# A change to a kernel

A Trainium2 kernel in Tile for eight cores. Each change is traced through the code before it is run; then its result is given, and at the end why.

## The inputs

From the reference program:

~~~python
kernel_name = 'mk_vit_tower_d1_tok_img1024_r4_765c38'
~~~

The reference program's inputs, by name, type and shape, before any split over the cores:

~~~text
x: bfloat16 [16, 3, 96, 96]
L0_tok_W: bfloat16 [256, 768]
L0_tok_b: bfloat16 [256]
L0_tok_class_token: bfloat16 [1, 1, 256]
L0_tok_pos_embedding: bfloat16 [1, 37, 256]
L0_attn_Wq: bfloat16 [256, 1024]
L0_attn_bq: bfloat16 [1024]
L0_attn_Wk: bfloat16 [256, 1024]
L0_attn_bk: bfloat16 [1024]
L0_attn_Wv: bfloat16 [256, 1024]
L0_attn_bv: bfloat16 [1024]
L0_attn_Wo: bfloat16 [1024, 256]
L0_attn_bo: bfloat16 [256]
L0_ffn_router_w: bfloat16 [256, 8]
L0_ffn_router_b: bfloat16 [8]
L0_ffn_w1: bfloat16 [8, 256, 1024]
L0_ffn_b1: bfloat16 [8, 1024]
L0_ffn_w2: bfloat16 [8, 1024, 256]
L0_ffn_b2: bfloat16 [8, 256]
~~~

## The kernel

This version passes the check below.

~~~python
from contextlib import ExitStack
import numpy as np
import ml_dtypes
import concourse.bass as bass
from concourse import mybir
from concourse.masks import make_identity
BF = mybir.dt.bfloat16
F32 = mybir.dt.float32
AF = mybir.ActivationFunctionType
ALU = mybir.AluOpType
AX = mybir.AxisListType
ET = mybir.EngineType
ALL = ("core_a", "core_b", "hbm")
GROUPS = [list(range(8))]
T = 74
N = 37
CAP = 93
BIG = 512.0
C_SEL, C_TRI, C_IOTA, C_NI = 0, 128, 202, 298
C_END = 384
BANK = {2: 2, 0: 3, 4: 4, 1: 5, 3: 6, 5: 7}
def input_shard_spec():
    return {
        "x": (ALL, None, None, None),
        "L0_ffn_w1": (ALL, None, None),
        "L0_ffn_b1": (ALL, None),
        "L0_ffn_w2": (ALL, None, None),
        "L0_ffn_b2": (ALL, None),
    }
def _consts():
    c = np.zeros((128, C_END), np.float32)
    for n in range(T):
        i = n % N
        c[i, C_SEL + n] = 1.0
        c[37 if i == 0 else 38, C_SEL + n] = 1.0
    a = np.arange(T)
    c[:T, C_TRI:C_TRI + T] = (a[:, None] < a[None, :]) - BIG * np.eye(T)
    c[:, C_IOTA:C_IOTA + CAP] = np.arange(CAP)[None, :]
    for j in range(N):
        c[j, C_NI + j] = -1.0
        c[64 + j, C_NI + N + j] = -1.0
    return c.astype(ml_dtypes.bfloat16)
def kernel(tc, ins, outs):
    nc = tc.nc
    ins = {k: v[tuple(slice(None) for _ in v.shape)] for k, v in ins.items()}
    out = outs[0][:, :, :]
    consts = nc.inline_tensor(_consts(), name="cst")
    with (
        tc.sbuf_pool(name="sb", bufs=1) as sb,
        tc.psum_pool(name="pp", bufs=1) as pp,
        nc.allow_low_precision(reason="bf16 operands"),
        tc.manual_schedule(engines={ET.PE, ET.Activation, ET.DVE, ET.Pool, ET.SP}),
    ):
        _body(tc, nc, ins, out, consts, sb, pp)
def _body(tc, nc, ins, out, consts, sb, pp):
    starters = {}
    keep = []
    def st(shape, dt, name):
        return sb.tile(shape, dt, name=name)
    def bank(slot, name, shape=(128, 512), dt=F32):
        keep.append(pp.tile(list(shape), dt, name=name, offset=2048 * BANK[slot], bufs=1))
        return keep[-1]
    def pair(slot, name):
        keep.append(pp.tile([128, 2, 512], F32, name=name, offset=2048 * BANK[slot], bufs=1))
        return keep[-1]
    def mm(o, lhsT, rhs, key):
        p0 = o.base_partition()
        q = tuple(range(p0 // 32, (p0 + o.shape[0] - 1) // 32 + 1))
        d = starters.setdefault(key if isinstance(key, str) else id(key), {})
        first = [x for x in q if x in d]
        assert len(first) in (0, len(q))
        nc.tensor.matmul(o, lhsT, rhs, start=not first, stop=True, skip_group_check=True)
        for x in q:
            d[x] = True
    xs = st([72, 768], BF, "xs")
    xr = st([72, 6, 128], BF, "xr")
    wn = st([128, 2, 768], BF, "wn")
    cst = st([128, C_END], BF, "cst")
    pb = st([128, 256], BF, "pb")
    wq = st([128, 2, 1024], BF, "wq")
    wk = st([128, 2, 1024], BF, "wk")
    wv = st([128, 2, 1024], BF, "wv")
    wo = st([128, 8, 256], BF, "wo")
    w1 = st([128, 2, 1024], BF, "w1")
    w2 = st([128, 8, 256], BF, "w2")
    rw = st([128, 2, 8], BF, "rw")
    bk = st([128, 128], BF, "bk")
    bv = st([128, 1024], BF, "bv")
    bq = st([128, 1024], BF, "bq")
    b1 = st([128, 1024], BF, "b1")
    bs = st([128, 512], BF, "bs")
    rb = st([T, 8], BF, "rb")
    bo, b2 = bs[:, 0:256], bs[:, 256:512]
    def kxm(nm):
        a = ins[nm] if "attn" in nm else ins[nm][0]
        return a.rearrange("(c p) d -> p c d", p=128)
    nc.scalar.preload_act_table_set("natural_log_exp_and_others")
    nc.vector.memset(pb[:], 0.0)
    nc.sync.dma_start(out=xs[:], in_=ins["x"].rearrange("b c (g p) w -> (b c g) (p w)", p=8))
    nc.scalar.dma_start(out=wn[:, 0], in_=ins["L0_tok_W"][0:128, :])
    nc.sync.dma_start(out=wn[:, 1], in_=ins["L0_tok_W"][128:256, :])
    nc.scalar.dma_start(out=cst[:], in_=consts[:, :])
    nc.scalar.dma_start(out=rw[:], in_=ins["L0_ffn_router_w"].rearrange("(c p) d -> p c d", p=128))
    wos = st([128, 256], BF, "wos")
    identt = st([128, 128], BF, "ident")
    make_identity(nc, identt[:])
    nc.gpsimd.dma_start(out=pb[37:38, :], in_=ins["L0_tok_class_token"][0])
    nc.gpsimd.dma_start(out=pb[38:39, :], in_=ins["L0_tok_b"].unsqueeze(0))
    ident = identt[:]
    sel = cst[:, C_SEL:C_SEL + T]
    tri = cst[0:T, C_TRI:C_TRI + T]
    iota = cst[:, C_IOTA:C_IOTA + CAP]
    negI = [cst[b * 64:b * 64 + N, C_NI + b * N:C_NI + b * N + N] for b in range(2)]
    iota2 = st([T, CAP, 2], BF, "iota2")
    hT = st([128, 8, 128], BF, "hT")
    ones = st([128, 256], BF, "ones")
    nc.vector.memset(ones[:], 1.0)
    epsc = st([128, 1], F32, "epsc")
    nc.vector.memset(epsc[:], 1e-5)
    pT = st([128, 6, T], BF, "pT")
    nc.vector.memset(pT[:].rearrange("p k (b t) -> p k b t", b=2)[:, :, :, 0:1], 0.0)
    xnT = st([128, 2, 128], BF, "xnT")
    nc.vector.memset(xnT[:, :, N:64], 0.0)
    nc.vector.memset(bv[:], 0.0)
    nc.vector.memset(bk[:], 0.0)
    nc.vector.memset(bq[:], 0.0)
    fours = st([128, 64], BF, "fours")
    nc.vector.memset(fours[:], BIG / 128)
    c256 = st([128, 128], BF, "c256")
    nc.vector.memset(c256[:], 1.0 / 256)
    nc.vector.memset(bs[:], 0.0)
    pid = nc.vector.partition_id()
    def half(w, nm, hf):
        nc.sync.dma_start(out=w[:, :, hf * 512:hf * 512 + 512], in_=kxm(nm)[:, :, hf * 512:hf * 512 + 512])
    half(wk, "L0_attn_Wk", 0)
    nc.sync.dma_start(out=pb[0:37, :], in_=ins["L0_tok_pos_embedding"][0])
    half(wq, "L0_attn_Wq", 0)
    nc.gpsimd.dma_start(out=bv[0:1, :], in_=ins["L0_attn_bv"].unsqueeze(0))
    nc.gpsimd.dma_start(out=bq[0:1, :], in_=ins["L0_attn_bq"].unsqueeze(0))
    pidp = nc.gpsimd.partition_id()
    nc.gpsimd.dma_start(out=wos[:], in_=ins["L0_attn_Wo"][bass.ds(pidp * 128, 128), :])
    half(wk, "L0_attn_Wk", 1)
    half(wq, "L0_attn_Wq", 1)
    half(wv, "L0_attn_Wv", 0)
    half(wv, "L0_attn_Wv", 1)
    for w, nm, n in ((wo, "L0_attn_Wo", 2), (w1, "L0_ffn_w1", 2), (w2, "L0_ffn_w2", 4)):
        k = w.shape[1] // n
        for j in range(n):
            nc.sync.dma_start(out=w[:, j * k:j * k + k], in_=kxm(nm)[:, j * k:j * k + k])
    nc.gpsimd.dma_start(out=bo[0:1, :], in_=ins["L0_attn_bo"].unsqueeze(0))
    nc.gpsimd.dma_start(out=b2[0:1, :], in_=ins["L0_ffn_b2"])
    nc.gpsimd.dma_start(out=rb[0:T, :], in_=ins["L0_ffn_router_b"].unsqueeze(0).to_broadcast([T, 8]))
    wall = st([128, 8, 16], BF, "wall")
    NP = 4
    W = 256 // NP
    xall = st([T, 8, 256], BF, "xall")
    mall = st([T, 8, 8], BF, "mall")
    oall = [st([CAP, 8, W], BF, f"oall{k}") for k in range(NP)]
    fall = st([T, 8, 256], BF, "fall")
    cm = tc.collective(replica_groups=GROUPS, shared_outs=[wall[:], mall[:], xall[:], fall[:]] + [o[:] for o in oall], sems=4 + NP)
    cc = cm.__enter__()
    sw, s0, s1, s2 = cc.sems[0:4]
    so = cc.sems[4:]
    def warm(o, n, cols=256):
        for _ in range(n):
            nc.tensor.matmul(o[:, 0:cols], ones[:, 0:128], ones[:, 0:cols], start=True, stop=True, skip_group_check=True)
    hps = [pp.tile([128, 512], F32, name=f"h{q}", offset=2048 * q, bufs=1) for q in range(2)]
    hx = [hps[q][0:T, 0:128] for q in range(2)]
    cols = [slice(0, 128), slice(128, 256)]
    warm(bank(5, "w0"), 8)
    for q in range(2):
        warm(hps[q], 1, 128)
    xrv = xr[:].rearrange("r w (p q) -> r w p q", p=8)
    xv = xs[:].rearrange("r (p w q) -> r w p q", p=8, w=6)
    nc.scalar.copy(xrv[:, 4:6], xv[:, 4:6])
    nc.scalar.dma_start(out=bk[0:8, :], in_=ins["L0_attn_bk"].rearrange("(c p) -> c p", p=128))
    for k in range(2):
        nc.vector.tensor_copy(xrv[:, 2 * k:2 * k + 2], xv[:, 2 * k:2 * k + 2])
    wT = st([128, 6, 256], BF, "wT")
    wps = {}
    def wtrans(dh):
        for q in range(2):
            wps[dh, q] = bank(2 + dh * 2 + q, f"wp{dh}{q}", (128, 3, 128), BF)
        for kt in range(6):
            nc.tensor.transpose(wps[dh, kt // 3][:, kt % 3, :], wn[:, dh, kt * 128:kt * 128 + 128], ident)
    def wevac(dh, q, eng):
        eng(wT[:, 3 * q:3 * q + 3, cols[dh]], wps[dh, q][:])
    xT = [bank(q, f"xT{q}", (128, 3, 72), BF) for q in range(2)]
    for gw in range(6):
        nc.tensor.transpose(xT[gw // 3][:, gw % 3, :], xr[:, gw, :], ident[0:72, 0:72])
    for q in range(2):
        for b in range(2):
            for half in range(2):
                o = pT[:].rearrange("p (c hf) t -> p c hf t", hf=2)[:, :, half, b * N + 1:b * N + 37].rearrange("p c (g w) -> p c g w", w=6)[:, :, :, q * 3:q * 3 + 3]
                i = xT[q][:].rearrange("p w (b c g h) -> p b h c g w", b=2, c=3, h=2)[:, b, half]
                (nc.vector.tensor_copy, nc.scalar.copy)[q](o, i)
    wtrans(0)
    wevac(0, 0, nc.scalar.copy)
    nc.vector.memset(b1[:, 0:512], 0.0)
    wevac(0, 1, nc.vector.tensor_copy)
    nc.vector.memset(b1[:, 512:1024], 0.0)
    wtrans(1)
    wevac(1, 0, nc.scalar.copy)
    wevac(1, 1, nc.vector.tensor_copy)
    for q in range(2):
        for kt in range(6):
            mm(hx[q], pT[:, kt, :], wT[:, kt, cols[q]], hps[q])
        mm(hx[q], sel, pb[:, cols[q]], hps[q])
    def stats(tag, lv, stt=None):
        mv = st([T, 2], F32, "mv" + tag)
        rs = st([T, 1], F32, "rs" + tag)
        if stt is None:
            stt = st([T, 2, 6], F32, "stt" + tag)
            for q in range(2):
                nc.vector.bn_stats(stt[:, q], hx[q])
        nc.vector.bn_aggr(mv[:], stt[:])
        nc.scalar.activation(lv, mv[:, 1:2], AF.Ln, bias=epsc[0:T, :])
        if tag == "a":
            nc.scalar.copy(biasT[:], btb[:, 0:16])
        nc.scalar.activation(rs[:], lv, AF.Exp, scale=-0.5)
        return mv, rs
    q_ps = [bank(2, "q0"), bank(4, "q1")]
    v_ps = [bank(3, "v0"), bank(5, "v1")]
    biasT = st([128, 16], F32, "biasT")
    rwf = st([128, 2, 8], F32, "rwf")
    xm = st([T, 256], BF, "xm")
    xn = st([T, 256], BF, "xn")
    for hf in range(2):
        mm(v_ps[hf][0:101, :], ones[:, 0:101], bv[:, hf * 512:hf * 512 + 512], v_ps[hf])
    btb = bank(0, "btb")
    mm(btb[:, 0:8], bk[:], ident[:, 0:8], btb)
    for q in range(2):
        mm(btb[:, 8:16], c256[:], rw[:, q, :], btb)
    for hf in range(2):
        for c4 in range(4):
            c = hf * 4 + c4
            mm(q_ps[hf][:, c4 * T:c4 * T + T], bq[:, c * 128:c * 128 + 128], ones[:, 0:T], q_ps[hf])
    for q in range(2):
        mm(q_ps[q][:, 296:424], wos[:, cols[q]], ident, q_ps[q])
    wh = st([128, 2, 128 + T], BF, "wh")
    hbT = wh[:, :, 128:128 + T]
    mv, rs = stats("a", bank(1, "lva")[0:T, 0:1])
    rwc = st([128, 2, 2, 8], BF, "rwc")
    nc.gpsimd.tensor_tensor(rwf[:], rw[:], biasT[:, 8:16].unsqueeze(1).to_broadcast([128, 2, 8]), op=ALU.subtract)
    nc.gpsimd.tensor_copy(rwc[:, :, 0], rwf[:])
    nc.gpsimd.tensor_tensor(rwc[:, :, 1], rwf[:], rwc[:, :, 0], op=ALU.subtract)
    nc.gpsimd.dma_start(out=b1[0:1, :], in_=ins["L0_ffn_b1"])
    for q in range(2):
        nc.vector.tensor_scalar(xm[:, cols[q]], hx[q], mv[:, 0:1], None, op0=ALU.subtract)
    nc.vector.tensor_scalar(xn[:, cols[0]], xm[:, cols[0]], rs[:], None, op0=ALU.mult)
    nc.vector.tensor_scalar(xn[:, cols[1]], xm[:, cols[1]], rs[:], None, op0=ALU.mult)
    xo = xnT[:].rearrange("p q (b t) -> p q b t", b=2)[:, :, :, 0:N]
    for q in range(2):
        mm(q_ps[q][:, 424:424 + T], xm[:, cols[q]], ident[0:T, 0:T], q_ps[q])
        mm(q_ps[q][:, 424:424 + T], bo[:, cols[q]], ones[:, 0:T], q_ps[q])
    for q in range(2):
        tpq = bank(q, f"tp{q}", (128, T), BF)
        nc.tensor.transpose(tpq[:], xn[:, cols[q]], ident[0:T, 0:T])
        i = tpq[:].rearrange("p (b t) -> p b t", b=2)
        if q == 0:
            nc.scalar.copy(xo[:, q], i)
        else:
            nc.vector.tensor_copy(xo[:, q], i)
    for q in range(2):
        mm(hx[q], ones[:, 0:T], bo[:, cols[q]], hps[q])
    for q in range(2):
        nc.scalar.copy(wh[:, q], q_ps[q][:, 296:424 + T])
    wr_ps = hps[1][:, 496:512]
    wrl = st([128, 16], F32, "wrl")
    wrf = st([128, 8], F32, "wrf")
    wr = st([128, 2, 8], BF, "wr")
    HC = 4 * N
    qT = [st([128, 4 * T + 32], BF, f"qT{hf}") for hf in range(2)]
    for hf in range(2):
        nc.vector.memset(qT[hf][:, 4 * T:], 0.0)
    kT = [st([128, 4 * T], BF, f"kT{hf}") for hf in range(2)]
    v = st([128, 1024], BF, "v")
    aT = st([128, 8, T], BF, "aT")
    MW = (64, 37)
    pt = {}
    k_ps = [None, None]
    def qk(hf, which, lo=0, hi=4):
        w = (wq, wk)[which]
        if which == 1 and lo == 0:
            k_ps[hf] = bank(hf, f"k{hf}")
        ps = (q_ps, k_ps)[which][hf]
        for q in range(2):
            for c4 in range(lo, hi):
                c = hf * 4 + c4
                mm(ps[:, c4 * T:c4 * T + T], w[:, q, c * 128:c * 128 + 128], xo[:, q], ps)
        s = slice(hf * 4 + lo, hf * 4 + hi)
        sT = slice(lo * T, hi * T)
        i = ps[:, lo * T:hi * T]
        if which == 0:
            nc.scalar.copy(qT[hf][:, sT], i)
        else:
            nc.vector.tensor_tensor(kT[hf][:, sT].rearrange("p (c t) -> p c t", t=T), i.rearrange("p (c t) -> p c t", t=T), biasT[:, s].unsqueeze(2).to_broadcast([128, hi - lo, T]), op=ALU.add)
    def vmm(hf, q, eng=None):
        ps = v_ps[hf]
        s = slice(hf * 512, hf * 512 + 512)
        mm(ps[0:101, :], xnT[:, q, 0:101], wv[:, q, s], ps)
        if eng:
            eng(v[0:101, s], ps[0:101, :])
    S_ps = {}
    def scores(hf):
        S = S_ps[hf] = pair((2, 4)[hf], f"s{hf}")
        for which in range(2):
            for c4 in range(4):
                for b in range(2):
                    for par in range(2):
                        r0 = par * 64
                        g = b if which else b ^ par
                        l, r = (kT[hf], qT[hf]) if which else (qT[hf], kT[hf])
                        t0 = c4 * T + b * N
                        mm(S[g * 64:g * 64 + MW[g], par, which * 256 + c4 * N:which * 256 + c4 * N + N], l[r0:r0 + 64, t0:t0 + MW[g]], r[r0:r0 + 64, t0:t0 + N], f"s{hf}{par}")
    ms = {}
    def rowmax(hf):
        m = ms[hf] = st([128, 2, 4], BF, f"m{hf}")
        nc.vector.tensor_reduce(m[0:101], S_ps[hf][0:101, :, 0:HC].rearrange("p a (c j) -> p a c j", j=N), axis=AX.X, op=ALU.max)
    pt = {}
    def probs(hf):
        S = S_ps[hf]
        for c4 in range(4):
            for b in range(2):
                for par in range(2):
                    g = b ^ par
                    mm(S[b * 64:b * 64 + MW[b], par, 256 + c4 * N:256 + c4 * N + N], ms[hf][g * 64:g * 64 + N, par, c4:c4 + 1].to_broadcast([N, MW[b]]), negI[g], f"s{hf}{par}")
        p = pt[hf] = st([128, 2, HC], BF, f"p{hf}")
        nc.scalar.activation(p[0:101], S[0:101, :, 256:256 + HC], AF.Exp)
    o_ps = {}
    l_ps = {}
    ld = {}
    rd = {}
    def sums(hf):
        if hf:
            ld[0] = pair(4, "l1")
            l = l_ps[1] = [ld[0][:, b, 0:HC] for b in range(2)]
        else:
            l = l_ps[0] = [h[:, 128:128 + HC] for h in hps]
        for par in range(2):
            for b in range(2):
                nc.tensor.matmul(l[b][par * 64:par * 64 + 64], ones[b * 64:b * 64 + N, 0:64], pt[hf][b * 64:b * 64 + N, par], start=hf == 1, stop=True, skip_group_check=True)
    def log0(b):
        nc.scalar.activation(l_ps[0][b], l_ps[0][b], AF.Ln)
    def recip0():
        rd[0] = st([128, 2, HC], F32, "rd0")
        for b in range(2):
            nc.scalar.activation(rd[0][:, b], l_ps[0][b], AF.Exp, scale=-1.0)
    halves = [slice(0, HC // 2), slice(HC // 2, HC)]
    def recip1():
        l = ld[0]
        d = [st([128, 2, HC // 2], F32, f"ld{k}")[:] for k in range(2)]
        rd[1] = st([128, 2, HC], F32, "rd1")
        for k in range(2):
            nc.scalar.activation(d[k], l[:, :, halves[k]], AF.Ln)
        for k in range(2):
            nc.scalar.activation(rd[1][:, :, halves[k]], d[k], AF.Exp, scale=-1.0)
    def values(hf):
        o = o_ps[hf] = pair((2, 3)[hf], f"o{hf}")
        for c4 in range(4):
            for b in range(2):
                for par in range(2):
                    hd = (hf * 4 + c4) * 2 + par
                    mm(o[par * 64:par * 64 + 64, b, c4 * N:c4 * N + N], v[b * 64:b * 64 + N, hd * 64:hd * 64 + 64], pt[hf][b * 64:b * 64 + N, par, c4 * N:c4 * N + N], f"o{hf}{b}")
    def norm(hf):
        for s in halves:
            c = slice(hf * 4 + s.start // N, hf * 4 + s.stop // N)
            nc.vector.tensor_tensor(aT[:, c, :].rearrange("p c (b i) -> p b c i", b=2), o_ps[hf][:, :, s].rearrange("p b (c i) -> p b c i", i=N), rd[hf][:, :, s].rearrange("p b (c i) -> p b c i", i=N), op=ALU.mult)
    def vcopy(hf, lo=0, hi=512):
        nc.vector.tensor_copy(v[0:101, hf * 512 + lo:hf * 512 + hi], v_ps[hf][0:101, lo:hi])
    qk(0, 1)
    qk(0, 0)
    qk(1, 1)
    qk(1, 0)
    for q in range(2):
        nc.tensor.matmul(wr_ps, wh[:, q, 0:128], rwc[:, q].rearrange("p k e -> p (k e)"), start=False, stop=True, skip_group_check=True)
    nc.scalar.copy(wrl[:], wr_ps)
    nc.gpsimd.tensor_tensor(wrf[:], wrl[:, 0:8], wrl[:, 8:16], op=ALU.add)
    nc.gpsimd.tensor_copy(wr[:, 0], wrf[:])
    nc.gpsimd.tensor_tensor(wr[:, 1], wrf[:], wr[:, 0], op=ALU.subtract)
    scores(0)
    rowmax(0)
    vmm(0, 0)
    scores(1)
    rowmax(1)
    cc.remote_dma_broadcast_einops(wall[:], wr[:].rearrange("p k e -> p (k e)"), remote_sem=sw, repeat="R p f -> S p R f")
    probs(0)
    vmm(0, 1)
    vcopy(0)
    vmm(1, 0)
    sums(0)
    log0(0)
    probs(1)
    vmm(1, 1)
    vcopy(1)
    log0(1)
    recip0()
    values(0)
    sums(1)
    recip1()
    norm(0)
    values(1)
    def wo_rows(*qc):
        for q, cs in qc:
            for c in cs:
                mm(hx[q], aT[:, c, :], wo[:, c, cols[q]], hps[q])
    lg = bank(4, "lg")
    def wo_lg(cs):
        for k in range(2):
            for c in cs:
                mm(lg[0:T, 0:8], aT[:, c, :], wall[:, c, k * 8:k * 8 + 8], lg)
    wo_rows((0, (0, 1)), (1, (0, 1)))
    wo_rows((0, (2, 3)), (1, (2, 3)))
    norm(1)
    nc.vector.tensor_copy(iota2[:], iota[0:T].unsqueeze(2).to_broadcast([T, CAP, 2]))
    wo_rows((0, (4, 5)), (1, (4,)))
    wo_rows((0, (6, 7)), (1, (5, 6, 7)))
    for q in range(2):
        for k in range(2):
            mm(lg[0:T, 0:8], hbT[:, q, :], rwc[:, q, k, :], lg)
    cc.wait_inc(sw, 16, acquire=[wall[:]])
    wo_lg(range(8))
    xm2 = st([T, 256], BF, "xm2")
    stt = st([T, 2, 6], F32, "sttb")
    for q in range(2):
        nc.vector.bn_stats(stt[:, q], hx[q])
    warm(bank(0, "wx"), 4)
    mv, rs = stats("b", bank(5, "lvb")[0:T, 0:1], stt)
    for q in range(2):
        nc.vector.tensor_scalar(xm2[:, cols[q]], hx[q], mv[:, 0:1], None, op0=ALU.subtract)
    lgt = st([T, 8], F32, "lgt")
    nc.vector.scalar_tensor_tensor(lgt[:], lg[0:T, 0:8], rs[:], rb[:], op0=ALU.mult, op1=ALU.add)
    xb = st([T, 256], BF, "xb")
    xc = [slice(0, 88), slice(88, 256)]
    for q in range(2):
        nc.scalar.activation(xb[:, xc[q]], xm2[:, xc[q]], AF.Copy, scale=rs[:])
    m8 = st([T, 8], F32, "m8")
    nc.vector.max(m8[:], lgt[:])
    mask = st([T, 8], BF, "mask")
    nc.vector.tensor_scalar(mask[:], lgt[:], m8[:, 1:2], None, op0=ALU.is_ge)
    nm = st([T, 1], F32, "nm")
    nc.vector.tensor_scalar(nm[:], m8[:, 0:1], -1.0, None, op0=ALU.mult)
    ge = st([T, 8], F32, "ge")
    gs = st([T, 1], F32, "gs")
    nc.scalar.activation(ge[:], lgt[:], AF.Exp, bias=nm[:], accum_out=gs[:])
    nc.scalar.preload_act_table(AF.Gelu)
    gr = st([T, 1], F32, "gr")
    nc.vector.reciprocal(gr[:], gs[:])
    gw = st([T, 8], F32, "gw")
    nc.vector.tensor_scalar(gw[:], ge[:], gr[:], None, op0=ALU.mult)
    keys = [bank(0, "key0"), bank(2, "key1")]
    kvs = [k[0:T, 0:32] for k in keys]
    fs = [bank(4, "f0"), bank(5, "f1")]
    def fbias(c):
        f = fs[c // 2]
        mm(f[:, (c % 2) * CAP:(c % 2) * CAP + CAP], b1[:, c * 128:c * 128 + 128], ones[:, 0:CAP], f)
    for c in range(4):
        fbias(c)
    for q in range(2):
        mm(kvs[q], ones[:, 0:T], fours[:, 0:32], keys[q])
    hres = st([T, 256], F32, "hres")
    for q in range(2):
        nc.scalar.copy(hres[:, cols[q]], hx[q])
    eo = [hps[k][:, 320:384] for k in range(2)]
    def eo_mm(k, lhsT, rhs):
        nc.tensor.matmul(eo[k], lhsT, rhs[:, k * 64:k * 64 + 64], start=False, stop=True, skip_group_check=True)
    warm(bank(1, "we"), 7)
    Sa = st([T, 3, CAP], BF, "Sa")
    Sd = st([T, 1, CAP], BF, "Sd")
    Sb = st([T, CAP, 2], BF, "Sb")
    Sc = [st([T, CAP], BF, f"Sc{k}") for k in range(2)]
    kb = st([T, 4], F32, "kb")
    kbh = st([T, 2], BF, "kbh")
    SoT = st([CAP, 8, 128], BF, "SoT")
    nc.gpsimd.memset(SoT[:, :, T:128], 0.0)
    nc.gpsimd.memset(hT[:, :, CAP:128], 0.0)
    kall = st([T, 64], F32, "kall")
    ko = st([T, 8], F32, "ko")
    k3 = [kv.rearrange("p (r e) -> p r e", e=8) for kv in kvs]
    def onehot(o, lo, n):
        kk = k3[0][:, lo:lo + n, bass.ds(pid, 1)].to_broadcast([T, n, CAP])
        nc.vector.tensor_tensor(o[:], iota[0:T].unsqueeze(1).to_broadcast([T, n, CAP]), kk, op=ALU.is_equal)
    with ExitStack() as stack:
        stack.push(cm)
        cc.remote_dma_broadcast_einops(xall[:, :, xc[0]], xb[:, xc[0]], remote_sem=s1, repeat="R p f -> S p R f")
        cc.remote_dma_broadcast_einops(mall[:], mask[:], remote_sem=s0, repeat="R p f -> S p R f")
        cc.remote_dma_broadcast_einops(xall[:, :, xc[1]], xb[:, xc[1]], remote_sem=s1, repeat="R p f -> S p R f")
        cc.wait_inc(s0, 16, acquire=[mall[:]])
        mf = mall[:].rearrange("p r e -> p (r e)")
        for q in range(2):
            mm(kvs[q], tri, mf[:, 32 * q:32 * q + 32], keys[q])
            for d in range(1, 4 + 4 * q):
                lo = max(d, 4 * q)
                mm(keys[q][0:T, 8 * lo - 32 * q:32], ones[0:T, 0:T], mf[:, 8 * (lo - d):8 * (4 + 4 * q - d)], keys[q])
        onehot(Sa, 0, 3)
        nc.vector.tensor_copy(kb[:].unsqueeze(2), k3[1][:, :, bass.ds(pid, 1)])
        nc.gpsimd.tensor_scalar(Sc[1][:], iota[0:T, :], kb[:, 3:4], None, op0=ALU.is_equal)
        nc.vector.tensor_copy(kbh[:].unsqueeze(2), k3[1][:, 0:2, bass.ds(pid, 1)])
        onehot(Sd, 3, 1)
        nc.vector.tensor_tensor(Sb[:], iota2[:], kbh[:].unsqueeze(1).to_broadcast([T, CAP, 2]), op=ALU.is_equal)
        nc.vector.tensor_scalar(Sc[0][:], iota[0:T, :], kb[:, 2:3], None, op0=ALU.is_equal)
        St = [Sa[:, 0], Sa[:, 1], Sa[:, 2], Sd[:, 0], Sb[:, :, 0], Sb[:, :, 1], Sc[0][:], Sc[1][:]]
        cc.wait_inc(s1, 32, acquire=[xall[:]])
        for q in range(2):
            nc.vector.tensor_copy(kall[:, 32 * q:32 * q + 32], kvs[q])
        nc.vector.tensor_copy(ko[:].unsqueeze(1), kall[:].rearrange("p (r e) -> p r e", e=8)[:, bass.ds(pid, 1), :])
        warm(bank(3, "wf"), 1)
        xg = [bank(3, "xg0"), bank(1, "xg1")]
        for r in range(8):
            for dc in range(2):
                mm(xg[dc][:, 0:CAP], xall[:, r, dc * 128:dc * 128 + 128], St[r], xg[dc])
        fs += [bank(0, "f2"), bank(2, "f3")]
        for c in range(4, 8):
            fbias(c)
        for k in range(2):
            eo_mm(k, ones[:, 0:128], b2)
        xgT = st([128, 2, CAP], BF, "xgT")
        nc.vector.tensor_copy(xgT[:, 0, :], xg[0][:, 0:CAP])
        nc.scalar.copy(xgT[:, 1, :], xg[1][:, 0:CAP])
        eok = [bank(3, "eo2"), bank(1, "eo3")]
        eo += [e[:, 0:64] for e in eok]
        order = (0, 1, 2, 3)
        for c2 in range(4):
            f = fs[c2]
            for q in range(2):
                for j in range(2):
                    c = c2 * 2 + j
                    mm(f[:, j * CAP:j * CAP + CAP], w1[:, q, c * 128:c * 128 + 128], xgT[:, q, :], f)
            if c2 == 3:
                for k in range(2):
                    mm(eo[2 + k], ones[:, 0:128], b2[:, 128 + k * 64:192 + k * 64], eok[k])
            nc.scalar.activation(hT[:, c2 * 2:c2 * 2 + 2, 0:CAP], f[:, 0:2 * CAP].rearrange("p (c t) -> p c t", c=2), AF.Gelu)
        So = st([T, 8, CAP], BF, "So")
        for e in range(8):
            nc.vector.tensor_scalar(So[:, e, :], iota[0:T, :], ko[:, e:e + 1], gw[:, e:e + 1], op0=ALU.is_equal, op1=ALU.mult)
        sp = bank(4, "sot", (128, 8, T), BF)
        eb = st([CAP, 256], BF, "eb")
        for k, j in ((0, 0), (1, 0), (2, 0), (3, 0), (0, 1), (1, 1), (0, 2), (1, 2), (2, 1), (0, 3), (1, 3), (2, 2), (2, 3), (3, 1), (3, 2), (3, 3)):
            for c in (2 * j, 2 * j + 1):
                eo_mm(k, hT[:, c, :], w2[:, c, :])
            if j == 3:
                (nc.vector.tensor_copy, nc.scalar.copy)[k % 2](eb[:, k * 64:k * 64 + 64], eo[k][0:CAP])
        for e in range(8):
            nc.tensor.transpose(sp[0:CAP, e, :], So[:, e, :], ident[0:T, 0:T])
        nc.vector.tensor_copy(SoT[:, :, 0:T], sp[0:CAP])
        for n in range(NP):
            cc.remote_dma_broadcast_einops(oall[n][:], eb[:, n * W:n * W + W], remote_sem=so[n], repeat="R p f -> S p R f")
        for n in range(NP):
            cc.wait_inc(so[n], 16, acquire=[oall[n][:]])
        fo = [st([T, W], BF, f"fo{n}") for n in range(NP)]
        for n, k in enumerate(order):
            cb_ps = bank((0, 2, 3, 1)[n], f"cmb{n}")
            for e in range(8):
                mm(cb_ps[:, 0:W], SoT[:, e, :], oall[n][:, e, :], cb_ps)
            nc.vector.tensor_tensor(fo[n][:], cb_ps[0:T, 0:W], hres[:, k * W:k * W + W], op=ALU.add)
        for n, k in enumerate(order):
            cc.remote_dma_broadcast_einops(fall[:, :, k * W:k * W + W], fo[n][:], remote_sem=s2, repeat="R p f -> S p R f")
        cc.wait_inc(s2, 16 * NP, acquire=[fall[:]])
    nc.sync.dma_start(out=out.rearrange("b n d -> (b n) d").rearrange("(r p) d -> p r d", p=T), in_=fall[:])
~~~

## The check

Each version is built for the chip and then run in the instruction-level simulator with its race detector on. The run must end, and the outputs must be finite and agree with the reference within bounds. A version can fail by a data race, a semaphore race, a deadlock, NaN or inf, wrong values, a read of memory that it has not written, or a refusal by the build. The simulator fills memory that was never written with NaN and refuses most reads of bytes that still belong to an earlier tile. Tile gives a tile its slot at its first write; tiles of one tag take their slots in the order in which the code first writes them, while other ready work may be reordered; a deadlock over slots is found when the kernel is built. The race detector takes semaphore waits and drains, with what follows from them, as order. Queue order serves between TensorE's matmuls and transposes, except in the row-tile case below; on another engine it does not order a compute instruction's write after an earlier compute instruction's read, whatever the distance. It also counts as data races, when nothing orders them, two engines on one PSUM bank and 32-partition quadrant, reads included; two matmuls from different row tiles of one tiling mode into one bank and quadrant; and two Pool instructions in which different Q7 cores both read or both write the same 16 partitions, the cores being counted from each operand's start partition. A wait on an engine's compute instruction covers its earlier compute instructions. Most reads of SBUF or PSUM bytes last written under another tensor's name are refused, padding included.

## Change 1, to the kernel above

~~~diff
--- before.py
+++ after.py
@@ -302,17 +302,18 @@
         if eng:
             eng(v[0:101, s], ps[0:101, :])
     S_ps = {}
-    def scores(hf):
-        S = S_ps[hf] = pair((2, 4)[hf], f"s{hf}")
-        for which in range(2):
-            for c4 in range(4):
-                for b in range(2):
-                    for par in range(2):
-                        r0 = par * 64
-                        g = b if which else b ^ par
-                        l, r = (kT[hf], qT[hf]) if which else (qT[hf], kT[hf])
-                        t0 = c4 * T + b * N
-                        mm(S[g * 64:g * 64 + MW[g], par, which * 256 + c4 * N:which * 256 + c4 * N + N], l[r0:r0 + 64, t0:t0 + MW[g]], r[r0:r0 + 64, t0:t0 + N], f"s{hf}{par}")
+    def scores(hf, which):
+        if not which:
+            S_ps[hf] = pair((2, 4)[hf], f"s{hf}")
+        S = S_ps[hf]
+        for c4 in range(4):
+            for b in range(2):
+                for par in range(2):
+                    r0 = par * 64
+                    g = b if which else b ^ par
+                    l, r = (kT[hf], qT[hf]) if which else (qT[hf], kT[hf])
+                    t0 = c4 * T + b * N
+                    mm(S[g * 64:g * 64 + MW[g], par, which * 256 + c4 * N:which * 256 + c4 * N + N], l[r0:r0 + 64, t0:t0 + MW[g]], r[r0:r0 + 64, t0:t0 + N], f"s{hf}{par}")
     ms = {}
     def rowmax(hf):
         m = ms[hf] = st([128, 2, 4], BF, f"m{hf}")
@@ -378,23 +379,25 @@
     nc.gpsimd.tensor_tensor(wrf[:], wrl[:, 0:8], wrl[:, 8:16], op=ALU.add)
     nc.gpsimd.tensor_copy(wr[:, 0], wrf[:])
     nc.gpsimd.tensor_tensor(wr[:, 1], wrf[:], wr[:, 0], op=ALU.subtract)
-    scores(0)
+    scores(0, 0)
     rowmax(0)
     vmm(0, 0)
-    scores(1)
+    scores(1, 0)
     rowmax(1)
     cc.remote_dma_broadcast_einops(wall[:], wr[:].rearrange("p k e -> p (k e)"), remote_sem=sw, repeat="R p f -> S p R f")
+    scores(0, 1)
     probs(0)
     vmm(0, 1)
     vcopy(0)
-    vmm(1, 0)
+    scores(1, 1)
+    probs(1)
     sums(0)
     log0(0)
-    probs(1)
+    log0(1)
+    recip0()
+    vmm(1, 0)
     vmm(1, 1)
     vcopy(1)
-    log0(1)
-    recip0()
     values(0)
     sums(1)
     recip1()
~~~

### Trace

1. The hunks, in the diff's order.
 - `scores(hf)` becomes `scores(hf, which)`. The `pair((2, 4)[hf], f"s{hf}")` tile is made only for `which == 0`. The loop over c4, b and par, the key `f"s{hf}{par}"` and the slices are unchanged.
 - The call `scores(0)` becomes `scores(0, 0)`, and `scores(1)` becomes `scores(1, 0)`.
 - `scores(0, 1)` is issued after `rowmax(1)` and the wall broadcast, right before `probs(0)`.
 - `vmm(1, 0)` moves below `recip0()`. `scores(1, 1)` is issued right before `probs(1)`, which moves ahead of `sums(0)`, and `log0(1)` and `recip0()` move ahead of `vmm(1, 0)`.
 - Banks, from `BANK`: S0 takes banks 2 and 3, S1 takes 4 and 5, v_ps takes 6 and 7, and hps takes 0 and 1.

2. Does the split lose the tile or the start flags? `S = S_ps[hf]` finds the tile made by the `which == 0` call, which always comes first. `starters` is keyed by the string, so its state lives across the two calls. For key "s00" the first trip (c4=0, b=0, par=0) has g=0, M=64, quadrants 0 and 1, start=True. Trip b=1, par=0 has g=1, partitions 64 to 100, quadrants 2 and 3, start=True. Every later matmul of that key has start=False. Columns 256 to 403 then have clear bits, so `which=1` overwrites at its first touch and `probs` adds to it. The only matmuls in banks 2 and 3 between the two calls are none: `vmm(0, 0)` goes to bank 6, `scores(1, 0)` to banks 4 and 5. The arithmetic is the same as before.

3. Does `rowmax(0)` still read written data? It reads `S_ps[hf][0:101, :, 0:HC]`, columns 0 to 147, all from `which=0`: c4*37 for c4 from 0 to 3 ends at 148, and partitions 0 to 63 and 64 to 100 are covered. The maximum never needed columns 256 and up. The read is covered.

4. `scores(0, 1)` writes banks 2 and 3 while `rowmax(0)` may be reading them on VectorE. Is that a bank conflict? Same-bank accesses by two engines within one tensor are serialized by the dependency tracking, so the first `which=1` matmul waits for `rowmax(0)`. That pair is closed. The same holds for `scores(1, 1)` and `rowmax(1)`.

5. Which row tiles write one bank and quadrant? In `scores` the operands are `l[r0:r0 + 64, ...]` with `r0 = par * 64`, so K=64 and the row tile is par*64. In `probs` the operands are `ms[hf][g * 64:g * 64 + N, ...]` and `negI[g]` with `g = b ^ par`, so K=37 and the row tile starts at g*64. Both have outputs of 64 or 37 columns starting at partition 0 or 64, so both run as 64-by-64 tiles.
 - `scores(0, 1)`, par=0, b=1: g=b=1, output partitions 64 to 100 of bank 2, row tile 0.
 - `probs(0)`, par=0, b=1: g=1^0=1, output `S[64:101, 0, 256 + ...]`, also bank 2 and partitions 64 to 100, row tile 64.
 - `scores(0, 1)`, par=1, b=1: bank 3, partitions 64 to 100, row tile 64. `probs(0)` there: g=1^1=0, row tile 0.
 - For b=0, par=0 both use row tile 0. For b=0, par=1, `probs` uses g=1, row tile 64, and `scores` uses par=1, row tile 64. Those agree.
 So quadrants 2 and 3 of both banks get writes from two different row tiles, and at the very same columns 256 + c4*37 to 256 + c4*37 + 36.

6. What orders those two groups? Before the change, `which=1` was issued before `rowmax(hf)`. The reduction read the bank after all 32 score matmuls, and `probs` reads `ms[hf]`, written by that reduction. So `probs` waited on VectorE, which had itself waited on the scores: the chain scores, rowmax, probs closed the row-tile switch. After the change `scores(0, 1)` comes after `rowmax(0)`. `probs(0)` still waits on `ms[0]`, but that wait was already satisfied before `scores(0, 1)` could start, and it says nothing of the `which=1` matmuls.

7. Is there another instruction between them that closes the gap? The lines are
 `scores(0, 1)`
 `probs(0)`
 with nothing between. The last trip of `scores(0, 1)` is c4=3, b=1, par=0 then par=1. `probs(0)` starts with c4=0, b=0, par=0 and par=1, which use row tiles 0 and 64 in quadrants 0 and 1, and its third matmul (b=1, par=0) enters bank 2, quadrants 2 and 3 from row tile 64, two matmuls after a row-tile-0 matmul into the same place. None of these waits on an engine other than TensorE for the `which=1` results.

8. Could queue order on TensorE serve? The check takes it between TensorE instructions except across row tiles. The Trainium skill's PSUM page states that different row tiles cannot access one PSUM bank at the same time, that the ISA does not restrict it, and that software must synchronize them; it measured an error or silently wrong sums for such writes. Automatic dependencies give two TensorE instructions queue order only, and leave row tiles uncovered. So the pair is a PSUM bank conflict that nothing orders.

9. `scores(1, 1)` and `probs(1)` are adjacent too, in banks 4 and 5, with the same row tiles: a second instance of the fault.

10. The remaining moves, briefly. `sums(0)` writes hps columns 128 to 275 with row tile b*64 into bank b. It reads `pt[0]` from the Exp of `probs(0)`, unaffected. `sums(1)` takes banks 4 and 5 as "l1" after the Exp of `probs(1)` has read S1, so the data chain through `pt[1]` orders it. `log0(1)` reads `l_ps[0][1]`, written by `sums(0)`. `vmm(1, 0)` and `vmm(1, 1)` still precede `vcopy(1)`, and v_ps[1] on bank 7 is read before `values(1)` takes banks 6 and 7. `values(0)` needs `v` from `vcopy(0)` and `pt[0]`, both issued earlier. No new operand kind appears.

11. Weighing: values, slots and flags hold, so nothing found points to wrong numbers, a deadlock or a build refusal. The row-tile switch in steps 5 to 8 lacks an order on every schedule, since the TensorE order is fixed by the code. The forecast is a data race in PSUM, met first at `probs(0)` against `scores(0, 1)` in banks 2 and 3, quadrants 2 and 3.

Verdict before the run: it fails with a data race (chance of passing: 7 in 100).

### Result

The version failed with a data race.

~~~text
concourse.bass_interp.WorkerRaceCondition: Worker process crashed during simulation: 1 (exit code 1), 2 (exit code 1), 3 (exit code 1), 4 (exit code 1), 5 (exit code 1), 6 (exit code 1), 7 (exit code 1), 8 (exit code 1)
Worker 1 raised bass_rust.PsumBankConflict: PSUM bank conflict (core 0): PE WRITE(s0_372) and the earlier PE WRITE(s0_372) both use PSUM bank 2, partitions 64-95, and nothing orders them: the earlier instruction is PE instruction #294 and engine PE is only synchronized with PE instructions through #230. PSUM collision: two Tensor Engine matmuls from different row tiles (stationary operands at SBUF partitions 0 and 64, tiling mode 64x64) write the same PSUM bank quadrant (partitions 64-100 and 64-100) without ordering. The PE array runs different row tiles of one tiling mode concurrently; on tr [cut]
Prior Instruction I-426 :  PE Matmult out=[dt.float32@s0_372_set+65903:[[1024, 37], [1, 37]]] in=[dt.bfloat16@qT0_320_set+259:[[328, 64], [1, 37]], dt.bfloat16@kT0_324_set+259:[[296, 64], [1, 37]]] start_tensor_calc=False stop_tensor_calc=True tile_size=(64, 64) tile_position=(0, 64) ldweights=False  layer=timed_kernel
Current Instruction I-430 :  PE Matmult out=[dt.float32@s0_372_set+65792:[[1024, 37], [1, 37]]] in=[dt.bfloat16@cst_105_set+24911:[[384, 37], [1, 37]], dt.bfloat16@m0_389_set+512:[[8, 37], [0, 37]]] start_tensor_calc=False stop_tensor_calc=True tile_size=(64, 64) tile_position=(64, 64) ldweights=False  layer=timed_kernel
Prior Instruction Traceback:
File "kernel.py", line 54, in kernel
_body(tc, nc, ins, out, consts, sb, pp)
File "kernel.py", line 388, in _body
scores(0, 1)
File "kernel.py", line 316, in scores
mm(S[g * 64:g * 64 + MW[g], par, which * 256 + c4 * N:which * 256 + c4 * N + N], l[r0:r0 + 64, t0:t0 + MW[g]], r[r0:r0 + 64, t0:t0 
~~~

## Trying a fix

Steps 5 to 9 found it: in bank 2, `probs(0)`'s I-430, row tile 64, follows `scores(0, 1)`'s I-426, row tile 0, with PE synchronized only through #230, short of #294. Each `which=1` group needs a cross-engine round trip, or another wait or an explicit drain, before its `probs`; existing waits suffice after reordering.

~~~diff
--- before.py
+++ after.py
@@ -383,15 +383,15 @@
     rowmax(0)
     vmm(0, 0)
+    scores(0, 1)
     scores(1, 0)
     rowmax(1)
     cc.remote_dma_broadcast_einops(wall[:], wr[:].rearrange("p k e -> p (k e)"), remote_sem=sw, repeat="R p f -> S p R f")
-    scores(0, 1)
+    scores(1, 1)
     probs(0)
     vmm(0, 1)
     vcopy(0)
-    scores(1, 1)
-    probs(1)
     sums(0)
     log0(0)
+    probs(1)
     log0(1)
     recip0()
~~~

`scores(1, 1)` waits for `rowmax(1)`, which waited for `scores(1, 0)` and so for the earlier `scores(0, 1)`; `probs(0)` follows. `sums(0)` waits for the Exp of `probs(0)`, which covers `scores(1, 1)`; `probs(1)` follows. No tile, operand or count changes, and the PSUM slots keep their first-write order. The risk is a wait on `rowmax(1)` that Tile leaves out for disjoint columns, but bank tracking should supply it. Chance of passing: 91 in 100.

The patched version passed the check.

The pass bears out the order for both `hf`, though no run tested either move alone and the patched version was not run on a chip. The patch cures the fault. It gives up `probs(1)` ahead of `sums(0)`, and `probs(0)` now also waits for `rowmax(1)`, itself behind `scores(0, 1)`. "needs a cross-engine round trip, or another wait or an explicit drain" holds only while the row tiles differ.

## Why change 1 failed

Two matmuls from different row tiles of one tiling mode that write one PSUM bank and quadrant need an order other than the TensorE queue; the check and the Trainium skill's PSUM page both have this rule. Before the change, `rowmax(hf)` stood between both score passes and `probs(hf)` and supplied it.

A chip could be harmed too, if the two overlap there: that page reports error 1004 at 4 or more columns, and these write 37. That overlap was not run on a chip.

The trace in hindsight. The forecast was right. Steps 5, 6 and 8 decided it.

Step 7 is false in "two matmuls after a row-tile-0 matmul into the same place". The last such write to bank 2 is the c4=3, b=1, par=0 trip of `scores(0, 1)`. The b=1, par=1 score matmul and the first two matmuls of `probs(0)` follow, so the third matmul of `probs(0)` comes four later.

The failing run reported the pair in bank 2. The bank 3 half and the second instance in step 9, `scores(1, 1)` against `probs(1)`, were not reported. In the patched version the row tiles still differ at both places, but waits through VectorE and ScalarE now order them.

To carry over. When a change moves matmuls past another engine's instruction, such as a VectorE read, whose waits used to stand between two groups writing one PSUM bank and quadrant, compare the groups' stationary start partitions. If they are different row tiles of one tiling mode, the TensorE queue does not order them, and a wait that covers the earlier group or an explicit drain must.
